# A change to a kernel

A Trainium2 kernel in raw Bass. Each change is traced through the code before it is run; then its result is given, and at the end why.

## The inputs

The reference program's inputs, by name, type and shape:

~~~text
x: float32 [8, 384, 32, 32]
L0_conv_qkvo_w: float32 [1536, 384, 1, 1]
L0_conv_qkvo_b: float32 [1536]
L0_conv_lepe_w: float32 [384, 1, 5, 5]
L0_conv_lepe_b: float32 [384]
L0_conv_proj_w: float32 [384, 384, 1, 1]
L0_conv_proj_b: float32 [384]
L1_conv_x_proj_weight: float32 [4, 44, 384]
L1_conv_dt_projs_weight: float32 [4, 384, 12]
L1_conv_dt_projs_bias: float32 [4, 384]
L1_conv_A_logs: float32 [1536, 16]
L1_conv_Ds: float32 [1536]
L1_conv_ln_weight: float32 [384]
L1_conv_ln_bias: float32 [384]
L2_conv_offset: float32 [48, 2]
L3_conv_wq: float32 [192, 384]
L3_conv_bq: float32 [192]
L3_conv_wk: float32 [192, 384]
L3_conv_bk: float32 [192]
L3_conv_wv: float32 [384, 384]
L3_conv_bv: float32 [384]
L3_conv_w_proj: float32 [384, 384]
L3_conv_b_proj: float32 [384]
L3_conv_bn_gamma: float32 [384]
L3_conv_bn_beta: float32 [384]
L3_conv_bn_mean: float32 [384]
L3_conv_bn_var: float32 [384]
L3_conv_w_se1: float32 [96, 384]
L3_conv_b_se1: float32 [96]
L3_conv_w_se2: float32 [384, 96]
L3_conv_b_se2: float32 [384]
~~~

## The kernel

This version passes the check below. Parts that the changes do not touch are left out, as marked.

~~~python
import numpy as np
import concourse.bass as bass
from concourse import mybir
from contextlib import ExitStack
F32 = mybir.dt.float32
ACT = mybir.ActivationFunctionType
ALU = mybir.AluOpType
AX = mybir.AxisListType
B, C, HH, WW = 8, 384, 32, 32
L = HH * WW
P = 128
NC = C // P
LB = L // P
HALF = 512
HEADS, HD = 12, 32
# ... lines 16 to 23 stand in the diff
SLOTS = 4
STEPS1 = K * NC * N
# ... lines 26 to 31 left out
SE = C // 4
# ... lines 33 to 35 left out
VEC = {n: i for i, n in enumerate(
    ["bq", "bk", "bv", "bo", "lepe_b", "proj_b", "D0", "D1", "D2", "D3", "ln_w", "ln_b",
     "dtb0", "dtb1", "dtb2", "dtb3", "bv3", "bproj3", "gamma", "beta", "mean", "var", "bse2"])}
NV = len(VEC)
DIRS = [(1, 0), (1, 1), (0, 0), (0, 1)]
# ... lines 41 to 48 stand in the diff
def slot_used(i):
    k, n = i // N, i % N
    return PER * k + NC * GN_ * (n // GN_) + (NC - 1) * GN_ + n % GN_
def scan_events(first, last):
# ... lines 53 to 60 left out
        for kind, lag, late in (("h", 1, 0.91), ("z", LAG, 0.92)):
# ... lines 62 to 77 left out
        for hf in range(2):
# ... lines 79 to 90 left out
        for kind, late in (("B", 1.0), ("C", 2.3)):
# ... lines 92 to 109 left out
def late_events():
    ev = [(0.5 + 1.6 * q, ("sh", q)) for q in range(6)]
# ... lines 112 to 126 left out
        at = 38.0 + u + (3.0 if u > 4 else 0.0)
# ... lines 128 to 130 left out
    for hf in range(2):
        for m in range(NC):
            at = 43.5 + 7.0 * hf + m
            ev += [(at, ("y3", NC * hf + m)), (at + 0.7, ("Y3", NC * hf + m))]
    ev += [(49.0, ("w3b",))] + [(53.3 + 0.7 * c, ("x3l", c)) for c in range(NC)]
    ev += [(54.1, ("p1",)), (54.5, ("p2",)), (55.1, ("p3",)), (55.5, ("p4",)), (56.1, ("p5",)), (56.3, ("p6",)),
# ... lines 137 to 142 stand in the diff
    ev += [(59.7 + 0.5 * i, ("qk", i)) for i in range(6)] + [(60.3 + 0.5 * i, ("Qk", i)) for i in range(6)]
# ... lines 144 to 169 stand in the diff
    ev += [(at + 3.3 + 0.5 * m, ("vo", m)) for m in range(NC)] + [(at + 3.9 + 0.5 * m, ("Vo", m)) for m in range(NC)]
    ev += [(at + 4.8, ("rg", 0)), (at + 5.0, ("rg", 1)), (at + 6.0, ("rg", 2))]
    ev += [(at + 6.1 + 0.5 * m, ("p0", m)) for m in range(NC)] + [(at + 6.7 + 0.5 * m, ("x1", m)) for m in range(NC)]
    ev += norm_events("scan", at + 8.0)
    return ev + [(at + 8.5 + 0.7 * c, ("x1s", c)) for c in range(NC)]
SCAN_KINDS = ("s", "a", "h", "z", "y", "m", "x", "d", "l", "t", "W", "K", "B", "C")
NORM_KINDS = ("ns", "nm", "nd", "nv", "ne", "nn")
EARLY = frozenset(e[0] for _, e in early_events() if e[0] not in NORM_KINDS)
LATE = frozenset(e[0] for _, e in late_events() if e[0] not in NORM_KINDS)
def in_order(*groups):
    out, reader, put_off = [], None, []
    for _, ev in sorted((pe for g in groups for pe in g), key=lambda pe: pe[0]):
        if ev[0] in "xd" and reader is not None:
# ... lines 183 to 189 stand in the diff
            reader, put_off = None, []
    return out
def is_late(ev):
    return ev[0] in LATE or (ev[0] in NORM_KINDS and ev[1] in ("blur", "attn3"))
# ... lines 194 to 200 stand in the diff
    seen = {("x", 0): 2, ("d", 0): 2 * NC if first else 2 * (NC - 1), ("x", 1): 0, ("d", 1): 0}
    out = []
    for ev in order:
        if ev[0] in "xd":
            out.append((side, None, None))
            side = None
# ... lines 207 to 211 left out
        elif ev == ("p2",) or (ev[0] in IN_BANK0 and ev[1] in IN_BANK0[ev[0]]):
            out.append((None, xs, ds))
            side, xs, ds = ev, None, None
        else:
# ... lines 216 to 233 stand in the diff
        ident = sb("ident", P)
        group_avg = sb("group_avg", NC * NC * P)
        vecs = sb("vecs", NV * NC)
        vec96 = sb("vec96", 5)
        lepe_w = sb("lepe_w", NC * 25)
# ... lines 239 to 258 left out
        K1 = 1024
        SIDE = 31 * K1
        R_ = sb("R", SIDE + 19840)
        ps = ctx.enter_context(nc.psum_tensor("ps", [P, 8, HALF], F32))
# ... lines 263 to 265 left out
        def side(at, words):
            return R_[:, SIDE + at:SIDE + at + words]
        def vec(name, c):
            i = VEC[name] * NC + c
            return vecs[:, i:i + 1]
        def banks(b):
            return ps[:, b:b + 2, :].rearrange("p b n -> p (b n)")
# ... lines 273 to 280 left out
        decay = [reg((21 + i) * K1, K1) for i in range(3)]
        state = [reg((24 + i) * K1, K1) for i in range(HELD)]
        xdbl = reg(30 * K1, K1)
        drive = banks(6)
        xa0 = chunks(side(3072, 3 * K1))
# ... lines 286 to 296 stand in the diff
        XA = chunks(side(15744, 3 * K1))
        XC = chunks(side(0, 3 * K1))
        ylast = blocks(side(3072, 3 * K1))
        gel = [side(6144 + c * K1, K1) for c in range(NC)]
        xn2 = chunks(side(3072, 3 * K1))
# ... lines 302 to 311 left out
        q3 = side(9216, 2 * K1).rearrange("p (c l) -> p c l", c=2)
# ... lines 313 to 321 left out
        nmx4, sums4, diff4 = (a[:, :].rearrange("p (r b f) -> p r b f", r=GH, b=LB) for a in (nmx, sums, diff))
# ... lines 323 to 370 left out
        s_ps = sem("scores_for_max", GROUPS0 * SB)
        s_max = sem("rowmax_ready", GROUPS0 * SB)
        s_sum = sem("half_sums_ready", GROUPS0 * SB)
        n_df = sem("max_differences_ready", GROUPS0)
        n_ex = sem("max_differences_exp", GROUPS0)
        n_l = sem("row_sums_ready", GROUPS0)
        n_ln = sem("row_logs_ready", GROUPS0)
        q2_in = sem("qk_moved", 16 * (4 + 8 * GROUPS0))
        mr_in = sem("maxrow_moved", 64 * GROUPS0)
# ... lines 380 to 391 stand in the diff
        vo_ps = sem("gate_projected", NC)
        vo_sb = sem("gate_evacuated", NC)
        r_sb = sem("gated_result_ready", NC)
        p0_ps = sem("proj0_in_psum", NC)
        x1 = sem("x1_ready", NC)
# ... lines 397 to 401 left out
        b_ld = [sem(f"b_row_loaded{i}", 16 * K * N // SLOTS) for i in range(SLOTS)]
        c_ld = [sem(f"c_row_loaded{i}", 16 * K * N // SLOTS) for i in range(SLOTS)]
# ... lines 404 to 462 left out
        block = ctx.enter_context(nc.Block())
        def img3(a, img):
            return a[img].rearrange("(c p) l -> p c l", p=P)
        def transposed(ap):
            return ap.rearrange("p (h w) -> p w h", w=WW)
# ... lines 468 to 474 stand in the diff
                              ("row_index", R_[:, 0:1]), ("col_row", R_[:, 32:64])]:
                sp.dma_start(dst, t[name]).then_inc(c_in.h, 16)
            with nc.allow_non_contiguous_dma(reason="48 offsets, once"):
                for q in range(4):
                    src = t["offset"][q * PG:(q + 1) * PG, :].rearrange("g d -> (g d)")
                    sp.dma_start(R_[32 * q:32 * q + 32, 64:64 + 2 * PG],
                                 src[None, :].to_broadcast([32, 2 * PG])).then_inc(c_in.h, 16)
                src = t["offset"].rearrange("g d -> (g d)")
                sp.dma_start(R_[:, 96:96 + 2 * POS], src[None, :].to_broadcast([P, 2 * POS])).then_inc(c_in.h, 16)
            def scan(img, kind, k, first=False):
                if kind == "W":
                    at = 64 * (k % 2)
                    sp.wait_ge(xd_sb.h, xd_sb.at(img, 2 * k + 2))
                    sp.dma_start(bc_d[k], xdbl[at:at + 2 * N, :]).then_inc(bc_st.h, 16)
                if kind == "K":
                    at = 64 * (k % 2) + 32
                    sp.wait_ge(bc_st.h, bc_st.at(img, 16 * (k + 1)))
                    sp.dma_start(w_dt[at:at + R, :], t["w_dt"][:, k * C:(k + 1) * C]).then_inc(wd_in.h, 16)
                if kind == "B":
# ... lines 494 to 496 left out
                    elif not first:
                        sp.wait_ge(b_sb.h, b_sb.at(img - 1, slot_used(i - SLOTS + K * N) + 1))
                    row = bc_d[i // N, i % N:i % N + 1, :]
                    sp.dma_start(rows_b[i % SLOTS], row.to_broadcast([P, L])).then_inc(b_ld[i % SLOTS].h, 16)
# ... lines 501 to 554 left out
            def early(img, kind, c=0, j=0, first=False):
# ... lines 556 to 563 left out
                if kind == "q2":
                    g = c
                    if g == 0:
                        sp.wait_ge(s_ps.h, s_ps.at(img, 1))
                        for pair in range(2):
# ... lines 569 to 578 stand in the diff
                    sp.wait_ge(n_row.h, n_row.at(img, g + 1))
                    for r in range(GH):
# ... lines 581 to 594 stand in the diff
                    sp.dma_start(img3(t["out"], img)[:, c, :], XA[:, c, :]).then_inc(x1_st.h, 16)
            for c in range(NC):
                early(0, "xa", c, first=None)
# ... lines 598 to 628 left out
        def _(pe):
            def group_mean(src, col):
                for m in range(NC):
                    near = [a for a in range(NC) if abs(a - m) < 2]
                    for a in near:
                        mm = pe.matmul(ps[:, 3, col + m:col + m + 1], ga[:, a, m, :], src[:, a:a + 1],
                                       start=a == near[0], stop=a == near[-1])
                return mm
            def project(dst, lhs, rhs, parts=P):
                for hf in range(2):
                    for c in range(NC):
                        mm = pe.matmul(dst[0:parts, hf * HALF:(hf + 1) * HALF], lhs[:, c], rhs(c, hf),
# ... lines 641 to 644 left out
            def turn_blocks(bank, src):
                for b in range(LB):
                    mm = pe.matmul(ps[:, bank + b // 4, (b % 4) * P:(b % 4 + 1) * P], src(b), ident[:, :],
                                   start=True, stop=True, is_transpose=True)
                return mm
# ... lines 650 to 654 left out
            def after_side(img, ev):
# ... lines 656 to 674 left out
                if kind == "vt":
                    pe.wait_ge(vt_sb.h, vt_sb.at(img + 1, n))
                if kind == "S":
# ... lines 678 to 683 stand in the diff
                    pe.wait_ge(vo_sb.h, vo_sb.at(img + 1, n))
                if kind == "p0":
                    pe.wait_ge(x1.h, x1.at(img + 1, n))
            def norm(img, kind, which):
                if which == "attn0" and kind == "nm":
                    pe.wait_ge(g0_stat.h, g0_stat.at(img, 1))
                    group_mean(gn0_t[:, 0:3], 0).then_inc(g0_mean.h, 1)
                if which == "attn0" and kind == "nv":
                    pe.wait_ge(g0_dev.h, g0_dev.at(img, 1))
                    group_mean(gn0_t[:, 16:19], 8).then_inc(g0_var.h, 1)
                if which == "scan" and kind == "nm":
                    pe.wait_ge(gu_stat.h, gu_stat.at(img, 1))
                    group_mean(gnu_t[:, 0:3], 0).then_inc(gu_mean.h, 1)
                if which == "scan" and kind == "nv":
                    pe.wait_ge(gu_dev.h, gu_dev.at(img, 1))
                    group_mean(gnu_t[:, 16:19], 8).then_inc(gu_var.h, 1)
                if which in ("blur", "attn3") and kind == "nm":
                    pe.wait_ge(gn_stat.h, gn_stat.at(img, 1 + (which == "attn3")))
                    group_mean(gn_t[:, 0:3], 0).then_inc(gn_mean.h, 1)
                if which in ("blur", "attn3") and kind == "nv":
                    pe.wait_ge(gn_dev.h, gn_dev.at(img, 1 + (which == "attn3")))
                    group_mean(gn_t[:, 16:19], 8).then_inc(gn_var.h, 1)
            def early(img, kind, a=0, j=0, scans=1, first=False):
# ... lines 707 to 710 left out
                if kind == "qk":
# ... lines 712 to 716 left out
                    project(banks(2 * (a % 2)), w0a[:, :, a * P:(a + 1) * P], rows_of(xa0)).then_inc(qk_ps.h, 1)
                if kind == "vt":
# ... lines 719 to 723 left out
                    for c in range(NC):
                        mm = pe.matmul(ps[:, b % 2, 0:C], xa0[:, c, b * P:(b + 1) * P], w0a[:, c, 2 * C:3 * C],
# ... lines 726 to 788 stand in the diff
                        pe.wait_ge(t_exp.h, t_exp.at(img, GROUPS0 * TB))
# ... lines 790 to 796 stand in the diff
                if kind == "p0":
# ... lines 798 to 800 left out
                    if m == 2:
                        pe.wait_ge(x1.h, x1.at(img, 1))
                    project(banks(2 * (m % 2)), wp0[:, :, m * P:(m + 1) * P], rows_of(heads)).then_inc(p0_ps.h, 1)
            wx = w_xproj[:, :].rearrange("p (c k r) -> p c k r", c=NC, k=K)
            def scan(img, kind, k, u=0, first=False):
# ... lines 806 to 809 left out
                if kind == "m":
                    c = u
                    pe.wait_ge(y_sb.h, y_sb.at(img, STEPS1 // 2 // GN_ - NC + c + 1))
                    turn_blocks(4, lambda b: ysum[:, b, c * P:(c + 1) * P]).then_inc(mg_ps.h, 1)
                    pe.wait_ge(mg_sb.h, mg_sb.at(img, c + 1))
                    turn_blocks(4, lambda b: turned[:, b * P:(b + 1) * P]).then_inc(mg_tp.h, 1)
                if kind == "x":
# ... lines 817 to 822 left out
                    for c in range(NC):
                        rhs = U[:, c, :]
                        rhs = transposed(rhs)[:, u * 16:u * 16 + 16, :] if cols else rhs[:, u * HALF:(u + 1) * HALF]
                        mm = pe.matmul(ps[0:XR, 0, :], wx[:, c, cols + 2 * back, :], rhs, start=c == 0, stop=c == NC - 1)
                    mm.then_inc(xd_ps.h, 1)
                if kind == "d":
                    c, hf = u // 2, u % 2
# ... lines 830 to 1000 left out
        def _(act):
            act.wait_ge(c_in.h, 16 * 14)
            act.activation(negA[:, :], negA[:, :], ACT.Exp).then_inc(pre_a.h, 1)
            act.wait_ge(pre_v.h, 1)
            for which, n in enumerate((PG, POS)):
                at = 1024 + which * 8192
                for lo, wide in [(at, n * 32)] + [(at + 2048 + 64 * j, n) for j in range(5)]:
                    act.activation(R_[:, lo:lo + wide], R_[:, lo:lo + wide], ACT.Exp, scale=-2.0).then_inc(pre_a.h, 1)
            act.wait_ge(pre_v.h, 3)
            def early(img, kind, a=0, j=0, scans=1, first=False):
                if kind == "Qk":
# ... lines 1012 to 1015 left out
                    if i < 3:
                        act.activation(q4[:, i, :], banks(2 * (i % 2)), ACT.Identity, bias=qb[:, i:i + 1], scale=SC0)\
                            .then_inc(qk_sb.h, 1)
                    else:
# ... lines 1020 to 1031 stand in the diff
                if kind == "N4":
# ... lines 1033 to 1062 stand in the diff
                    act.wait_ge(vo_ps.h, vo_ps.at(img, m + 1))
                    if m == 2:
                        act.wait_ge(r_sb.h, r_sb.at(img, 1))
                    act.activation(gate0[m % 2], banks(2 * (m % 2)), ACT.Identity, bias=vec("bo", m)).then_inc(vo_sb.h, 1)
            def scan(img, kind, k, u=0, first=False):
# ... lines 1068 to 1071 left out
                if kind == "x":
# ... lines 1073 to 1078 left out
                    act.activation(xdbl[at:at + XR, u * HALF:(u + 1) * HALF], ps[0:XR, 0, :], ACT.Copy).then_inc(xd_sb.h, 1)
                if kind == "d":
                    c, hf = u // 2, u % 2
# ... lines 1082 to 1085 left out
                    act.activation(dt[:, c, hf * HALF:(hf + 1) * HALF], ps[:, 0, :], ACT.Relu,
                                   bias=vec(f"dtb{cols + 2 * back}", c))
                    act.activation(part, ps[:, 0, :], ACT.Abs, bias=vec(f"dtb{cols + 2 * back}", c)).then_inc(dt_abs.h, 1)
                    act.drain()
                    act.activation(part, part, ACT.Exp, scale=-1.0)
                if kind == "l":
                    act.drain()
                    act.activation(dtu[:, u, :], dtu[:, u, :], ACT.Ln, bias=1.0).then_inc(dt_ln.h, 1)
# ... lines 1094 to 1114 left out
            def late(img, kind, u=0):
# ... lines 1116 to 1149 left out
                if kind == "Y3":
                    hf, m = u // NC, u % NC
                    act.wait_ge(y3_ps.h, y3_ps.at(img, u + 1))
                    act.activation(y3[:, m, hf * HALF:(hf + 1) * HALF], ps[:, 2 + m % 2, :], ACT.Identity,
                                   bias=vec("bv3", m), accum_out=se_t[:, u:u + 1]).then_inc(y3_sb.h, 1)
# ... lines 1155 to 1192 left out
        def _(pool):
# ... lines 1194 to 1197 left out
            def norm(img, which):
                if which == "attn0":
                    pool.wait_ge(g0_eps.h, g0_eps.at(img, 1))
                    pool.tensor_tensor(gn0_t[:, 32:35], gn0_t[:, 24:27], half_neg[:, 0:3], ALU.pow).then_inc(g0_rstd.h, 1)
                if which == "scan":
                    pool.wait_ge(gu_eps.h, gu_eps.at(img, 1))
                    pool.tensor_tensor(gnu_t[:, 32:35], gnu_t[:, 24:27], half_neg[:, 0:3], ALU.pow).then_inc(gu_rstd.h, 1)
# ... lines 1205 to 1210 stand in the diff
                    cols, back = DIRS[k]
                    pool.wait_ge(dt_sum.h, dt_sum.at(img, k * NC + c + 1))
# ... lines 1213 to 1216 left out
                    pool.tensor_tensor(d_out, d_in, u_in, ALU.mult).then_inc(dt_sb.h, 1)
                if kind == "h":
                    i, k, c, n = place(k)
                    slot = (k * N + n) % SLOTS
                    if c == 0:
                        pool.wait_ge(c_ld[slot].h, c_ld[slot].at(img, 16 * ((k * N + n) // SLOTS + 1)))
# ... lines 1223 to 1225 left out
                    pool.tensor_tensor(state[i % HELD], state[i % HELD], rows_c[slot], ALU.mult).then_inc(hc_sb.h, 1)
            def late(img, kind, u=0):
                if kind == "ln1":
                    pool.wait_ge(ln_st.h, ln_st.at(img, 1))
# ... lines 1230 to 1237 stand in the diff
            for ev in in_order(scan_events(True, False), early_events()):
                if ev[0] in "th":
# ... lines 1240 to 1251 stand in the diff
                if ev[0] in "th":
                    scan(B - 1 + ev[1], ev[0], *ev[2:])
                elif is_late(ev):
# ... lines 1255 to 1261 left out
        def _(v):
# ... lines 1263 to 1266 left out
            for which, (n, off) in enumerate(((PG, R_[:, 64:64 + 2 * PG].rearrange("p (g d) -> p g d", d=2)[:, :, 1]),
# ... lines 1268 to 1299 left out
                for j in range(5):
                    ins = v.tensor_tensor(taps[j], taps[j], taps[j], ALU.mult)
# ... lines 1302 to 1340 left out
            v.tensor_tensor(bvl, vec3("bv"), vec3("lepe_b"), ALU.add)
# ... lines 1342 to 1362 left out
            def normalize(dst, src, t):
                for c in range(NC):
                    ins = v.tensor_scalar(dst[:, c, :], src[:, c, :], t[:, 3 + c:4 + c], t[:, 32 + c:33 + c],
                                          ALU.subtract, ALU.mult)
                return ins
            def norm(img, kind, which):
                if which == "attn0":
                    if kind == "ns":
                        v.wait_ge(xa_in.h, xa_in.at(img, 16 * NC))
                        channel_stats(xa0, gn0_t).then_inc(g0_stat.h, 1)
                    if kind == "nd":
                        v.wait_ge(g0_mean.h, g0_mean.at(img, 1))
                        deviation(gn0_t).then_inc(g0_dev.h, 1)
                    if kind == "ne":
                        v.wait_ge(g0_var.h, g0_var.at(img, 1))
                        var_eps(gn0_t).then_inc(g0_eps.h, 1)
                    if kind == "nn":
                        v.wait_ge(g0_rstd.h, g0_rstd.at(img, 1))
                        normalize(xa0, xa0, gn0_t).then_inc(g0_out.h, 1)
                if which == "scan":
                    if kind == "ns":
                        v.drain()
                        channel_stats(XA, gnu_t).then_inc(gu_stat.h, 1)
                    if kind == "nd":
                        v.wait_ge(gu_mean.h, gu_mean.at(img, 1))
                        deviation(gnu_t).then_inc(gu_dev.h, 1)
                    if kind == "ne":
                        v.wait_ge(gu_var.h, gu_var.at(img, 1))
                        var_eps(gnu_t).then_inc(gu_eps.h, 1)
                    if kind == "nn":
                        v.wait_ge(gu_rstd.h, gu_rstd.at(img, 1))
                        normalize(U, XA, gnu_t).then_inc(gu_out.h, 1)
                if which in ("blur", "attn3"):
                    g = int(which == "attn3")
                    if kind == "ns":
                        v.drain()
                        channel_stats(XC, gn_t).then_inc(gn_stat.h, 1)
                    if kind == "nd":
                        v.wait_ge(gn_mean.h, gn_mean.at(img, g + 1))
                        deviation(gn_t).then_inc(gn_dev.h, 1)
                    if kind == "ne":
                        v.wait_ge(gn_var.h, gn_var.at(img, g + 1))
                        var_eps(gn_t).then_inc(gn_eps.h, 1)
                    if kind == "nn":
                        v.wait_ge(gn_rstd.h, gn_rstd.at(img, g + 1))
                        normalize((xn2, xn3)[g], XC, gn_t).then_inc(gn_out.h, 1)
# ... lines 1409 to 1411 left out
            def early(img, kind, a=0, j=0, scans=1):
                if kind in ("ns", "nd", "ne", "nn"):
                    norm(img, kind, a)
                if kind == "Vt":
                    v.wait_ge(vt_ps.h, vt_ps.at(img, a + 1))
                    v.tensor_copy(vT[:, a, :], ps[:, a % 2, 0:C]).then_inc(vt_sb.h, 1)
# ... lines 1418 to 1427 stand in the diff
                    v.drain()
                    v.tensor_tensor(diff4, nmax3[:, :, :, None].to_broadcast([P, GH, LB, 2]), nmx4, ALU.subtract)\
                        .then_inc(n_df.h, 1)
                if kind == "N3":
                    v.wait_ge(s_sum.h, s_sum.at(img, SB * (a + 1)))
# ... lines 1433 to 1435 left out
                    v.tensor_reduce(logs3, diff4, AX.X, ALU.add).then_inc(n_l.h, 1)
# ... lines 1437 to 1440 left out
                if kind == "M":
                    v.wait_ge(n_ps.h, n_ps.at(img, a + 1))
                    v.tensor_copy(nrow[:, :], ps[:, 0, 0:P]).then_inc(n_row.h, 1)
                if kind == "xn":
                    v.wait_ge(xb_in.h, xb_in.at(img, 16 * NC))
                    normalize(xn0, xn0, gn0_t).then_inc(g0_again.h, 1)
                if kind == "rg":
# ... lines 1448 to 1454 stand in the diff
                    m = a
                    if m == 0:
                        v.wait_ge(xr_in.h, xr_in.at(img, 16 * NC))
                    v.wait_ge(p0_ps.h, p0_ps.at(img, m + 1))
                    v.scalar_tensor_tensor(XA[:, m, :], banks(2 * (m % 2)), vec("proj_b", m), XA[:, m, :],
                                           ALU.add, ALU.add).then_inc(x1.h, 1)
            def scan(img, kind, k, u=0, first=False):
# ... lines 1462 to 1475 left out
                if kind == "s":
                    i, k, c, n = place(k)
                    slot = (k * N + n) % SLOTS
                    if c == 0:
                        v.wait_ge(b_ld[slot].h, b_ld[slot].at(img, 16 * ((k * N + n) // SLOTS + 1)))
# ... lines 1481 to 1652 left out
~~~

## The check

Each version is built for the chip and then run in the instruction-level simulator with its race detector on. The run must end, and the outputs must be finite and agree with the reference within bounds. A version can fail by a data race, a semaphore race, a deadlock, NaN or inf, wrong values, a read of memory that it has not written, or a refusal by the build. The simulator fills memory that was never written with NaN and refuses most reads of bytes that still belong to an earlier tile.

## Change 1, to the kernel above

~~~diff
--- before.py
+++ after.py
@@ -16,8 +16,9 @@
 SC0 = HD ** -0.5
 GH = 4
 GROUPS0 = HEADS // GH
-SB = 4 * LB
-TB = 2 * LB * (GH // 2)
+SB = 2 * LB * GH
+TB = 2 * LB * GH
+TAPS = 25
 K, R, N = 4, 12, 16
 XR = R + 2 * N
 GN_ = 4
@@ -41,8 +42,8 @@
 DIRS = [(1, 0), (1, 1), (0, 0), (0, 1)]
 PER = STEPS1 // K
 AHEAD = 1.25
-S_STEPS, N_STEPS, T_STEPS = 9, 3, 20
-DIAGS = 8
+S_FIRST, S_STEPS, T_STEPS, T_LAST = 12.0, 25.0, 28.0, 22.0
+DIAGS = 4
 def place(i):
     k, u = i // PER, i % PER
     return i, k, u // GN_ % NC, GN_ * (u // (NC * GN_)) + u % GN_
@@ -137,6 +138,18 @@
            (57.1, ("p7",))]
     ev += [(57.5 + 0.5 * m, ("f", m)) for m in range(NC)] + [(58.1 + 0.5 * m, ("fx", m)) for m in range(NC)]
     return ev + [(58.9 + 0.7 * c, ("out", c)) for c in range(NC)]
+def first_pass(g, at, steps, late_max, late_sum):
+    ev = []
+    for n in range(SB):
+        t = at + n * steps / SB
+        ev += [(t, ("S", SB * g + n)), (t + late_max, ("R", SB * g + n)), (t + late_sum, ("P", SB * g + n))]
+    ev += [(at + 3.0, ("q2", g))] + ([(at + 3.5, ("k2", 0))] if g == 0 else [])
+    at += steps + 0.4
+    return ev + [(at, ("N1", g)), (at + 0.02, ("N2", g)), (at + 0.7, ("N3", g)), (at + 0.72, ("N4", g)), (at + 1.4, ("N5", g)),
+                 (at + 1.45, ("N", g)), (at + 2.0, ("M", g)), (at + 2.1, ("mr", g)), (at + 2.15, ("tv", g)),
+                 (at + (2.2 if g == 0 else 3.0), ("pv", g))]
+def second_bank(a):
+    return 2 if a < (GROUPS0 - 1) * TB else (2, 0, 1)[a % TB % 3]
 def early_events():
     ev = [(53.0 + 0.6 * c, ("xa", c)) for c in range(NC)] + [(55.0 + 0.8 * j, ("w0", j)) for j in range(3)]
     ev += norm_events("attn0", 55.0)
@@ -144,26 +157,28 @@
     ev += [(62.6 + 0.3 * b, ("vt", b)) for b in range(LB)] + [(63.2 + 0.3 * b, ("Vt", b)) for b in range(LB)]
     ev += [(65.9, ("vz",))]
     at = 66.0
+    ev += first_pass(0, at, S_FIRST, 0.15, 0.32)
+    at += S_FIRST + 2.8
     for g in range(GROUPS0):
-        for n in range(SB):
-            t = at + n * S_STEPS / SB
-            ev += [(t, ("S", SB * g + n)), (t + 0.30, ("R", SB * g + n)), (t + 0.32, ("P", SB * g + n))]
-        ev += [(at + (3.0 if g == 0 else 0.3), ("q2", g))]
-        at += S_STEPS + 0.1
-        ev += [(at, ("N1", g)), (at + 0.02, ("N2", g)), (at + 0.7, ("N3", g)), (at + 0.72, ("N4", g)), (at + 1.5, ("N5", g)),
-               (at + 1.55, ("N", g)), (at + 2.0, ("M", g)), (at + 2.1, ("mr", g))]
-        ev += [(at + 0.3, ("tv", g)), (at + 0.4, ("pv", g))]
-        at += N_STEPS - 0.1
-        apart = T_STEPS / TB
+        last = g == GROUPS0 - 1
+        steps = T_LAST if last else T_STEPS
+        if not last:
+            ev += first_pass(g + 1, at + 0.4, S_STEPS, 0.35, 0.60)
+        apart = steps / TB
         for j in range(TB):
             t = at + apart * j
-            ev += [(t, ("T", TB * g + j)), (t + 0.02, ("E", TB * g + j))]
-            if j % 2:
-                ev += [(t + apart + 0.01, ("V", (TB * g + j) // 2))]
-        ev += [(at + 0.5 + 0.7 * j, ("dg", g, j)) for j in range(25)]
-        ev += [(at + 4 * apart + 0.7 * j + 0.3, ("dw", g, j)) for j in range(25)]
-        ev += [(at + T_STEPS + apart + 0.2, ("O", g))]
-        at += T_STEPS + 1
+            ev += [(t, ("T", TB * g + j)), (t + (1.0 if last else 0.5) * apart + 0.005, ("E", TB * g + j))]
+            if j % GH == GH - 1:
+                ev += [(t + 2.2 * apart, ("V", (TB * g + j) // GH))]
+        half = steps / 2
+        for hf in range(2):
+            for j in range(TAPS):
+                t = at + half * hf + 6.4 * apart + (half - 4 * apart) * j / TAPS
+                ev += [(t - 1.6, ("dg", g, TAPS * hf + j)), (t, ("dw", g, TAPS * hf + j))]
+            ev += [(at + half * (hf + 1) + 1.8 * apart, ("O", 2 * g + hf))]
+        at += steps + 0.2
+        ev += [(at, ("k2", g + 1))] if not last else []
+        at += 1.2
     ev += [(at - 0.3 + 0.5 * c, ("xb", c)) for c in range(NC)] + [(at + 1.1, ("wg",))]
     ev += [(at + 2.9 + 0.5 * c, ("xr", c)) for c in range(NC)]
     ev += [(at + 3.1, ("xn",))]
@@ -183,7 +198,7 @@
             put_off.append(ev)
             continue
         out.append(ev)
-        if ev[0] == "T" or (ev[0] == "S" and ev[1] % 2 == 0):
+        if (ev[0] == "T" and second_bank(ev[1]) == 0) or (ev[0] == "S" and ev[1] % 2 == 0):
             reader = ("E" if ev[0] == "T" else "P", ev[1])
         if ev == reader:
             out += put_off
@@ -194,7 +209,8 @@
 def is_early(ev):
     return ev[0] in EARLY or (ev[0] in NORM_KINDS and ev[1] in ("attn0", "scan"))
 IN_BANK0 = {"lt": (0, 2), "m2": (0, 2, 4), "q3": (0, 2), "v3": range(0, LB, 2), "s3": range(LB), "f": (0, 2),
-            "qk": (0, 2, 4), "vt": range(0, LB, 2), "S": range(0, GROUPS0 * SB, 2), "N": range(GROUPS0), "T": range(GROUPS0 * TB),
+            "qk": (0, 2, 4), "vt": range(0, LB, 2), "S": range(0, GROUPS0 * SB, 2), "N": range(GROUPS0), "tv": range(GROUPS0),
+            "T": [a for a in range(GROUPS0 * TB) if second_bank(a) == 0],
             "vo": (0, 2), "p0": (0, 2)}
 def bank0_users(order, first):
     side, xs, ds = None, None, None if first else (0, 2 * (NC - 1))
@@ -216,18 +232,18 @@
             out.append((None, None, None))
     return out
 class Signal:
-    def __init__(self, handle, per):
-        self.h, self.per = handle, per
+    def __init__(self, handle, per, first):
+        self.h, self.per, self.first = handle, per, first
     def at(self, img, n):
-        return img * self.per + (n + 1)
+        return img * self.per + (n + self.first)
 def build(nc, t):
     ctx = ExitStack()
     with ctx:
         def sb(name, cols, parts=P):
             return ctx.enter_context(nc.sbuf_tensor(name, [parts, cols], F32))
         signals = []
-        def sem(name, per):
-            s = Signal(ctx.enter_context(nc.semaphore(name)), per)
+        def sem(name, per, first=1):
+            s = Signal(ctx.enter_context(nc.semaphore(name)), per, first)
             if per:
                 signals.append(s)
             return s
@@ -286,11 +302,11 @@
         w0a = chunks(side(12288, NC * 3 * C))
         k4, q4, vT = chunks(side(0, 3 * K1)), chunks(side(6144, 3 * K1)), blocks(side(15744, 3 * K1))
         heads = chunks(side(9216, 3 * K1))
-        pT = [side(at, K1).rearrange("p (j q) -> p j q", j=2) for at in (3072, 4096, 5120, 12288)]
-        q2 = [[side(at, K1) for at in pair] for pair in ((10240, 11264), (6144, 11264), (6144, 7168))]
+        pT = [side(at + HALF * j, HALF) for at in (3072, 4096, 5120, 12288) for j in range(2)]
+        q2 = [[side(at, K1) for at in pair] for pair in ((10240, 11264), (0, 6144), (1024, 7168))]
         k2 = [side(13312, K1), side(18816, K1)]
         vpad = side(14336, 36 * 36)
-        diag = [[side(6144 + K1 * g + P * i, P) for i in range(DIAGS)] for g in range(GROUPS0)]
+        diag = [[side(9216 + K1 * g + HALF + P * i, P) for i in range(DIAGS)] for g in range(GROUPS0)]
         xn0 = chunks(side(6144, 3 * K1))
         wo0, wp0 = chunks(side(3072, NC * C)), chunks(side(3072 + NC * C, NC * C))
         gate0 = [side(12288, K1), side(13312, K1)]
@@ -380,12 +396,12 @@
         n_sb = sem("negmax_ready", GROUPS0)
         n_ps = sem("negmax_turned", GROUPS0)
         n_row = sem("maxrow_ready", GROUPS0)
-        t_ps = sem("scoresT_ready", GROUPS0 * TB)
-        t_exp = sem("probsT_ready", GROUPS0 * TB)
-        pv_ps = sem("products_done", GROUPS0 * TB // 2)
-        dg_sb = sem("tap_diagonal_ready", 25 * GROUPS0)
-        dg_ps = sem("tap_summed", 25 * GROUPS0)
-        o_sb = sem("heads_ready", GROUPS0)
+        t_ps = sem("scoresT_ready", GROUPS0 * TB, 401)
+        t_exp = sem("probsT_ready", GROUPS0 * TB, 401)
+        pv_ps = sem("products_done", GROUPS0 * TB // GH)
+        dg_sb = sem("tap_diagonal_ready", 2 * TAPS * GROUPS0)
+        dg_ps = sem("tap_summed", 2 * TAPS * GROUPS0)
+        o_sb = sem("heads_ready", 2 * GROUPS0)
         vz_sb = sem("padding_zeroed", 1)
         lv_ps = sem("v_transposed", NC)
         lv_sb = sem("v_padded", NC)
@@ -468,7 +484,7 @@
         @block.sync
         def _(sp):
             for s in signals:
-                sp.sem_inc(s.h, 1)
+                sp.sem_inc(s.h, s.first)
             for name, dst in [("ident", ident[:, :]), ("group_avg", group_avg[:, :]), ("vecs", vecs[:, :]),
                               ("vec96", vec96[0:QC3, :]), ("lepe_w", lepe_w[:, :]), ("A_logs", negA[:, :]),
                               ("w_xproj", w_xproj[:, :]),
@@ -569,10 +585,16 @@
                             for row in (HD, HD + 64):
                                 sp.dma_start(k2[pair][row:row + 1, :], ones[0:LB, :]).then_inc(q2_in.h, 16)
                     else:
-                        sp.wait_ge(pv_ps.h, pv_ps.at(img, 2 * LB * g))
+                        sp.wait_ge(t_ps.h, t_ps.at(img, TB * (g - 1) + 1))
                     for r in range(GH):
                         rows = slice(64 * (r % 2), 64 * (r % 2) + HD)
                         sp.dma_start(q2[g][r // 2][rows, :], q4[HD * r:HD * r + HD, g, :]).then_inc(q2_in.h, 16)
+                if kind == "k2":
+                    g = c
+                    if g:
+                        sp.wait_ge(t_ps.h, t_ps.at(img, TB * g))
+                    for r in range(GH):
+                        rows = slice(64 * (r % 2), 64 * (r % 2) + HD)
                         sp.dma_start(k2[r // 2][rows, :], k4[HD * r:HD * r + HD, g, :]).then_inc(q2_in.h, 16)
                 if kind == "mr":
                     g = c
@@ -581,14 +603,14 @@
                         row = 64 * (r % 2) + HD
                         sp.dma_start(q2[g][r // 2][row:row + 1, :], nrow[HD * r:HD * r + LB, :]).then_inc(mr_in.h, 16)
                 if kind == "xb":
-                    sp.wait_ge(pv_ps.h, pv_ps.at(img, GROUPS0 * TB // 2))
+                    sp.wait_ge(pv_ps.h, pv_ps.at(img, GROUPS0 * TB // GH))
                     sp.dma_start(xn0[:, c, :], img3(t["x"], img)[:, c, :]).then_inc(xb_in.h, 16)
                 if kind == "wg":
-                    sp.wait_ge(pv_ps.h, pv_ps.at(img, GROUPS0 * TB // 2))
+                    sp.wait_ge(pv_ps.h, pv_ps.at(img, GROUPS0 * TB // GH))
                     sp.dma_start(wo0, t["w_qkvo"][:, :, 3 * C:4 * C]).then_inc(wb_in.h, 16)
                     sp.dma_start(wp0, t["w_proj0"]).then_inc(wb_in.h, 16)
                 if kind == "xr":
-                    sp.wait_ge(pv_ps.h, pv_ps.at(img, GROUPS0 * TB // 2))
+                    sp.wait_ge(pv_ps.h, pv_ps.at(img, GROUPS0 * TB // GH))
                     sp.dma_start(XA[:, c, :], img3(t["x"], img)[:, c, :]).then_inc(xr_in.h, 16)
                 if kind == "x1s":
                     sp.wait_ge(x1.h, x1.at(img, c + 1))
@@ -678,6 +700,8 @@
                     pe.wait_ge(s_sum.h, s_sum.at(img + 1, n))
                 if kind == "N":
                     pe.wait_ge(n_row.h, n_row.at(img + 1, n))
+                if kind == "tv":
+                    pe.wait_ge(lv_sb.h, lv_sb.at(img + 1, n))
                 if kind == "T":
                     pe.wait_ge(t_exp.h, t_exp.at(img + 1, n))
                 if kind == "vo":
@@ -726,63 +750,60 @@
                                        start=c == 0, stop=c == NC - 1)
                     mm.then_inc(vt_ps.h, 1)
                 if kind == "S":
-                    g, qc, hf, pair = a // SB, a % SB // 4, a % 4 // 2, a % 2
+                    g, qc, hf, r = a // SB, a % SB // 8, a % 8 // 4, a % 4
                     if a == 0:
                         pe.wait_ge(qk_sb.h, qk_sb.at(img, 6))
                         pe.wait_ge(vt_sb.h, vt_sb.at(img, LB))
-                    if a >= 2:
+                    if a % SB >= 2:
                         pe.wait_ge(s_sum.h, s_sum.at(img, a - 1))
-                    if a % SB == 0 and g:
-                        pe.wait_ge(t_exp.h, t_exp.at(img, TB * g))
-                    if a % SB == 1 and g:
-                        pe.wait_ge(o_sb.h, o_sb.at(img, g))
-                    for r in (2 * pair, 2 * pair + 1):
-                        mm = pe.matmul(ps[:, r, :], q4[HD * r:HD * r + HD, g, qc * P:(qc + 1) * P],
-                                       k4[HD * r:HD * r + HD, g, hf * HALF:(hf + 1) * HALF], start=True, stop=True)
-                    mm.then_inc(s_ps.h, 1)
+                    elif g:
+                        pe.wait_ge(lv_sb.h, lv_sb.at(img, g))
+                    pe.matmul(ps[:, a % 2, :], q4[HD * r:HD * r + HD, g, qc * P:(qc + 1) * P],
+                              k4[HD * r:HD * r + HD, g, hf * HALF:(hf + 1) * HALF], start=True, stop=True).then_inc(s_ps.h, 1)
                 if kind == "N":
                     pe.wait_ge(n_sb.h, n_sb.at(img, a + 1))
                     pe.matmul(ps[:, 0, 0:P], negm[:, :], ident[:, :], start=True, stop=True, is_transpose=True)\
                         .then_inc(n_ps.h, 1)
                 if kind == "T":
-                    g, kb, qh, pair = a // TB, a % TB // 4, a % 4 // 2, a % 2
-                    bank = 0 if scans else 4 * (a % 2)
-                    if a % TB == 0:
+                    g, qh, kb, r, n = a // TB, a % TB // 32, a % 32 // 4, a % 4, a % TB
+                    if n == 0:
                         pe.wait_ge(n_row.h, n_row.at(img, g + 1))
                         pe.wait_ge(q2_in.h, q2_in.at(img, 16 * (4 + 8 * (g + 1))))
                         pe.wait_ge(mr_in.h, mr_in.at(img, 64 * (g + 1)))
-                    if scans and a:
+                    if second_bank(a) == 2 and g < GROUPS0 - 1:
+                        if a:
+                            pe.wait_ge(t_exp.h, t_exp.at(img, a))
+                    elif n == 0:
                         pe.wait_ge(t_exp.h, t_exp.at(img, a))
-                    if not scans and a >= 2:
-                        pe.wait_ge(t_exp.h, t_exp.at(img, a - 1))
-                    for j in range(2):
-                        rows = slice(64 * j, 64 * j + HD + 1)
-                        mm = pe.matmul(ps[:, bank + j, :], k2[pair][rows, kb * P:(kb + 1) * P],
-                                       q2[g][pair][rows, qh * HALF:(qh + 1) * HALF], start=True, stop=True)
-                    mm.then_inc(t_ps.h, 1)
+                    elif n < 3:
+                        pe.wait_ge(lv_sb.h, lv_sb.at(img, NC))
+                    else:
+                        pe.wait_ge(t_exp.h, t_exp.at(img, a - 2))
+                    rows = slice(64 * (r % 2), 64 * (r % 2) + HD + 1)
+                    pe.matmul(ps[:, second_bank(a), :], k2[r // 2][rows, kb * P:(kb + 1) * P],
+                              q2[g][r // 2][rows, qh * HALF:(qh + 1) * HALF], start=True, stop=True).then_inc(t_ps.h, 1)
                 if kind == "V":
-                    g, kb, qh = a // (2 * LB), a % (2 * LB) // 2, a % 2
-                    if kb == 0 and qh == 0:
-                        pe.wait_ge(lv_sb.h, lv_sb.at(img, g + 1))
-                    pe.wait_ge(t_exp.h, t_exp.at(img, 2 * a + 2))
+                    g, qh, kb = a // (2 * LB), a // LB % 2, a % LB
+                    if kb == 0 and a:
+                        pe.wait_ge(o_sb.h, o_sb.at(img, a // LB))
+                    pe.wait_ge(t_exp.h, t_exp.at(img, GH * a + GH))
                     for r in range(GH):
-                        mm = pe.matmul(ps[HD * r:HD * r + HD, 2 + qh, :], vT[:, kb, P * g + HD * r:P * g + HD * r + HD],
-                                       pT[(2 * a + r // 2) % 4][:, r % 2, :], start=kb == 0, stop=kb == LB - 1,
-                                       skip_group_check=True)
+                        mm = pe.matmul(ps[HD * r:HD * r + HD, 3, :], vT[:, kb, P * g + HD * r:P * g + HD * r + HD],
+                                       pT[(GH * a + r) % 8], start=kb == 0, stop=kb == LB - 1, skip_group_check=True)
                     mm.then_inc(pv_ps.h, 1)
                 if kind == "dw":
-                    m = a
+                    m, hf, tap = a, j // TAPS, j % TAPS
                     vp = vpad.rearrange("p (h w) -> p h w", w=36)
-                    pe.wait_ge(dg_sb.h, dg_sb.at(img, 25 * m + j + 1))
-                    for hf in range(2):
-                        win = vp[:, j // 5 + 16 * hf:j // 5 + 16 * hf + 16, j % 5:j % 5 + WW]
-                        mm = pe.matmul(ps[:, 2 + hf, :], diag[m][j % DIAGS], win, start=False, stop=False,
-                                       skip_group_check=True)
-                    mm.then_inc(dg_ps.h, 1)
+                    if j == 0:
+                        pe.wait_ge(lv_sb.h, lv_sb.at(img, m + 1))
+                    pe.wait_ge(dg_sb.h, dg_sb.at(img, 2 * TAPS * m + j + 1))
+                    win = vp[:, tap // 5 + 16 * hf:tap // 5 + 16 * hf + 16, tap % 5:tap % 5 + WW]
+                    pe.matmul(ps[:, 3, :], diag[m][j % DIAGS], win, start=False, stop=False, skip_group_check=True)\
+                        .then_inc(dg_ps.h, 1)
                 if kind == "tv":
                     m = a
-                    pe.wait_ge(s_sum.h, s_sum.at(img, SB * (m + 1)))
-                    turn_blocks(2, lambda b: vT[:, b, m * P:(m + 1) * P]).then_inc(lv_ps.h, 1)
+                    pe.wait_ge(n_row.h, n_row.at(img, m + 1))
+                    turn_blocks(0, lambda b: vT[:, b, m * P:(m + 1) * P]).then_inc(lv_ps.h, 1)
                 if kind == "vo":
                     m = a
                     if m == 0:
@@ -790,7 +811,7 @@
                         pe.wait_ge(g0_again.h, g0_again.at(img, 1))
                         pe.wait_ge(wb_in.h, wb_in.at(img, 32))
                     if m == 1:
-                        pe.wait_ge(o_sb.h, o_sb.at(img, NC))
+                        pe.wait_ge(o_sb.h, o_sb.at(img, 2 * NC))
                     if m == 2:
                         pe.wait_ge(vo_sb.h, vo_sb.at(img, 1))
                     project(banks(2 * (m % 2)), wo0[:, :, m * P:(m + 1) * P], rows_of(xn0)).then_inc(vo_ps.h, 1)
@@ -1020,12 +1041,10 @@
                         act.activation(k4[:, i - 3, :], banks(2 * (i % 2)), ACT.Identity, bias=vec("bk", i - 3))\
                             .then_inc(qk_sb.h, 1)
                 if kind == "P":
-                    g, qc, hf, pair = a // SB, a % SB // 4, a % 4 // 2, a % 2
+                    qc, hf, r = a % SB // 8, a % 8 // 4, a % 4
                     act.wait_ge(s_max.h, s_max.at(img, a + 1))
-                    for r in (2 * pair, 2 * pair + 1):
-                        ins = act.activation(ps[:, r, :], ps[:, r, :], ACT.Exp, bias=nmx4[:, r, qc, hf:hf + 1],
-                                             accum_out=sums4[:, r, qc, hf:hf + 1])
-                    ins.then_inc(s_sum.h, 1)
+                    act.activation(ps[:, a % 2, :], ps[:, a % 2, :], ACT.Exp, bias=nmx4[:, r, qc, hf:hf + 1],
+                                   accum_out=sums4[:, r, qc, hf:hf + 1]).then_inc(s_sum.h, 1)
                 if kind == "N2":
                     act.wait_ge(n_df.h, n_df.at(img, a + 1))
                     act.activation(diff[:, :], diff[:, :], ACT.Exp).then_inc(n_ex.h, 1)
@@ -1033,30 +1052,22 @@
                     act.wait_ge(n_l.h, n_l.at(img, a + 1))
                     act.activation(logs[:, :], logs[:, :], ACT.Ln).then_inc(n_ln.h, 1)
                 if kind == "O":
-                    act.wait_ge(pv_ps.h, pv_ps.at(img, 2 * LB * (a + 1)))
-                    act.activation(heads[:, a, :], banks(2), ACT.Copy).then_inc(o_sb.h, 1)
-                if kind == "dg":
-                    m = a
-                    if j == 0:
-                        act.wait_ge(q2_in.h, q2_in.at(img, 16 * (4 + 8 * (m + 1))))
-                    if j >= DIAGS:
-                        act.wait_ge(dg_ps.h, dg_ps.at(img, 25 * m + j - DIAGS + 1))
-                    act.activation(diag[m][j % DIAGS], ident[:, :], ACT.Copy, scale=lepe_w[:, m * 25 + j:m * 25 + j + 1])\
-                        .then_inc(dg_sb.h, 1)
+                    g, qh = a // 2, a % 2
+                    act.wait_ge(pv_ps.h, pv_ps.at(img, LB * (a + 1)))
+                    act.activation(heads[:, g, qh * HALF:(qh + 1) * HALF], ps[:, 3, :], ACT.Copy).then_inc(o_sb.h, 1)
                 if kind == "E":
-                    bank = 0 if scans else 4 * (a % 2)
                     act.wait_ge(t_ps.h, t_ps.at(img, a + 1))
-                    if a >= 4:
-                        act.wait_ge(pv_ps.h, pv_ps.at(img, (a - 4) // 2 + 1))
-                    act.activation(pT[a % 4].rearrange("p j q -> p (j q)"), banks(bank), ACT.Exp).then_inc(t_exp.h, 1)
+                    if a >= 8:
+                        act.wait_ge(pv_ps.h, pv_ps.at(img, (a - 8) // GH + 1))
+                    act.activation(pT[a % 8], ps[:, second_bank(a), :], ACT.Exp).then_inc(t_exp.h, 1)
                 if kind == "pv":
                     m = a
                     act.wait_ge(lv_ps.h, lv_ps.at(img, m + 1))
                     act.wait_ge(vz_sb.h, vz_sb.at(img, 1))
                     if m:
-                        act.wait_ge(dg_ps.h, dg_ps.at(img, 25 * m))
+                        act.wait_ge(dg_ps.h, dg_ps.at(img, 2 * TAPS * m))
                     inner = vpad.rearrange("p (h w) -> p h w", w=36)[:, 2:34, 2:34]
-                    act.activation(inner, banks(2).rearrange("p (h w) -> p h w", w=WW), ACT.Identity, bias=vec("bv", m))\
+                    act.activation(inner, banks(0).rearrange("p (h w) -> p h w", w=WW), ACT.Identity, bias=vec("bv", m))\
                         .then_inc(lv_sb.h, 1)
                 if kind == "Vo":
                     m = a
@@ -1205,6 +1216,14 @@
                 if which in ("blur", "attn3"):
                     pool.wait_ge(gn_eps.h, gn_eps.at(img, 1 + (which == "attn3")))
                     pool.tensor_tensor(gn_t[:, 32:35], gn_t[:, 24:27], half_neg[:, 0:3], ALU.pow).then_inc(gn_rstd.h, 1)
+            def diagonal(img, m, j):
+                if j >= DIAGS:
+                    pool.wait_ge(dg_ps.h, dg_ps.at(img, 2 * TAPS * m + j - DIAGS + 1))
+                elif j == 0:
+                    pool.wait_ge(t_ps.h, t_ps.at(img, TB * m + 1))
+                tap = m * TAPS + j % TAPS
+                pool.tensor_tensor(diag[m][j % DIAGS], ident[:, :], lepe_w[:, tap:tap + 1].to_broadcast([P, P]), ALU.mult)\
+                    .then_inc(dg_sb.h, 1)
             def scan(img, kind, k, u=0, next_drive=True):
                 if kind == "t":
                     c = u
@@ -1230,8 +1249,11 @@
                     pool.tensor_tensor(ln_t[:, 16:24], ln_t[:, 24:32], half_neg[:, 0:8], ALU.pow).then_inc(ln_r.h, 1)
                 if kind == "ne":
                     norm(img, u)
-            norm(0, "attn0")
-            norm(0, "scan")
+            for ev in in_order(early_events()):
+                if ev[0] == "ne":
+                    norm(0, ev[1])
+                if ev[0] == "dg":
+                    diagonal(0, *ev[1:])
             for ev in in_order(first_scan_events()):
                 if ev[0] == "t":
                     scan(0, ev[0], *ev[2:])
@@ -1240,12 +1262,16 @@
                     scan(ev[1], ev[0], *ev[2:])
                 elif ev[0] == "ne":
                     norm(1, ev[1])
+                elif ev[0] == "dg":
+                    diagonal(1, *ev[1:])
             with pool.Fori(1, B - 1) as img:
                 for ev in in_order(scan_events(False, False), late_events(), early_events()):
                     if ev[0] in "th":
                         scan(img + ev[1], ev[0], *ev[2:])
                     elif is_early(ev) and ev[0] == "ne":
                         norm(img + 1, ev[1])
+                    elif ev[0] == "dg":
+                        diagonal(img + 1, *ev[1:])
                     elif is_late(ev):
                         late(img - 1, *ev[0:2])
             for ev in in_order(scan_events(False, True), late_events()):
@@ -1418,10 +1444,9 @@
                 if kind == "vz":
                     v.memset(vpad, 0.0).then_inc(vz_sb.h, 1)
                 if kind == "R":
-                    qc, hf, pair = a % SB // 4, a % 4 // 2, a % 2
+                    qc, hf, r = a % SB // 8, a % 8 // 4, a % 4
                     v.wait_ge(s_ps.h, s_ps.at(img, a + 1))
-                    v.tensor_reduce(nmx4[:, 2 * pair:2 * pair + 2, qc, hf], ps[:, 2 * pair:2 * pair + 2, :], AX.X, ALU.max,
-                                    negate=True).then_inc(s_max.h, 1)
+                    v.tensor_reduce(nmx4[:, r, qc, hf:hf + 1], ps[:, a % 2, :], AX.X, ALU.max, negate=True).then_inc(s_max.h, 1)
                 if kind == "N1":
                     v.wait_ge(s_max.h, s_max.at(img, SB * (a + 1)))
                     v.tensor_reduce(nmax3, nmx4, AX.X, ALU.min)
@@ -1448,7 +1473,7 @@
                     m = a
                     v.drain()
                     v.wait_ge(vo_sb.h, vo_sb.at(img, m + 1))
-                    v.wait_ge(o_sb.h, o_sb.at(img, m + 1))
+                    v.wait_ge(o_sb.h, o_sb.at(img, 2 * m + 2))
                     v.scalar_tensor_tensor(heads[:, m, :], heads[:, m, :], bvl[:, m:m + 1], gate0[m % 2], ALU.add, ALU.mult)\
                         .then_inc(r_sb.h, 1)
                 if kind == "x1":
~~~

### Trace

1. Hunks in diff order.
 - Constants: SB = 2*8*4 = 64 (was 32), TB = 64 (was 32), TAPS = 25, DIAGS 8 to 4.
 - Schedule: new `first_pass`, `second_bank`; `early_events` overlaps the scores of group g+1 with T/V/dw of group g; new events `k2`, per-half `dw`, per-half `O`.
 - `in_order`, `IN_BANK0`: T counts as a bank 0 user only where `second_bank` is 0; `tv` becomes one.
 - `Signal.first`, 401 for `t_ps` and `t_exp`.
 - Side layout: `pT` is 8 buffers of 512 words; `q2[1]` is at 0 and 6144, `q2[2]` at 1024 and 7168; `diag` is at 9216+1024g+512.
 - Semaphore totals of `pv_ps`, `dg_sb`, `dg_ps`, `o_sb`.
 - SP: `q2`/`k2` split, waits on `t_ps`.
 - PE: S in banks 0/1, T in bank 2 (or 2,0,1), V and dw in bank 3, `tv` in banks 0,1.
 - ACT: P, O, E, `pv`; `dg` leaves ACT.
 - Pool: new `diagonal`.
 - Vector: R on one bank, `rg` waits `2 * m + 2`.

2. Signal offset. `sp.sem_inc(s.h, s.first)` and `at` returning `img * per + (n + first)` both use 401 for these two. For img 0, n 0 the wait value is 401, met by the initial increment; n = 1 needs 402. The others keep 1. Consistent.

3. S and banks 0/1. a = 0 waits `qk_sb` at 6 and `vt_sb` at 8. a = 2 waits `s_sum` 1, so P(0) has left bank 0; a = 63 waits 62, so P(61) has left bank 1. For g = 1, a = 64 and 65 wait `lv_sb` 1, which is `pv` 0 having read banks 0 and 1. R(a) precedes P(a) through `s_max`, so each bank has one user at a time.

4. q2 and k2 overwrites. q2[1] lies over k4 chunk 0 (0..1023) and q4 chunk 0 (6144..7167). Their readers are S of group 0 and the moves of q2/k2 of group 0. SP waits `t_ps` at 64*0+1; T(0) itself waits `q2_in` at 16*12 (4 ones, 4 q2, 4 k2) and `n_row`, which follows S of group 0. For g = 1, k2 waits `t_ps` 64, the last T of group 0 done. T(64) waits 16*20, every move issued up to then, since q2 of group 2 waits T(128)'s predecessor count 65. Closed by `sp.wait_ge(t_ps.h, t_ps.at(img, TB * (g - 1) + 1))`.

5. T, E and pT. T(a) in bank 2 waits `t_exp` a, so E(a-1) is done. The last group takes banks 2,0,1: n = 0 waits all earlier E; n = 1, 2 wait `lv_sb` 3; n = 3 waits `t_exp` a-2, which is E(a-3), the previous user of that bank. E(8) waits `pv_ps` 1, and V(0) used pT 0..3; E(12) waits 2. These agree.

6. Pool diagonals. `ident` and `lepe_w` with `diag` are all SBUF, and the output is fp32, so Pool does not touch PSUM. j = 4 waits `dg_ps` 1, the release of slot 0. j = 0 waits `t_ps` 64m+1; diag[1] at 10752 sits inside q2[0][0] (10240..11263), whose reader T of group 0 is over by then. diag[2] at 11776 sits in q2[0][1], also finished.

7. V, dw and O share bank 3. The order on PE is by event time; with a = apart and half = 32a:
 - V for j%4 == 3 is at `t + 2.2 * apart`: first at 3a+2.2a = 5.2a, last of half 0 (j = 31) at 31a+2.2a = 33.2a.
 - dw is at `6.4 * apart + (half - 4 * apart) * j / TAPS`: j = 0 at 6.4a, j = 23 at 6.4a+28a*0.92 = 32.16a, j = 24 at 6.4a+26.88a = 33.28a.
 - O is at 32a+1.8a = 33.8a on ACT.
 The first dw follows V's `start=kb == 0`, which is right. Does the last dw come before the last V? No: 33.28a is later than 33.2a. With T_STEPS 28, a = 0.4375: V at 14.525, dw tap 24 at 14.56, O at 14.79. With T_LAST 22, a = 0.34375: 11.4125, 11.44, 11.61875. The same holds in half 1, each plus 32a. `in_order` puts off only x and d events, so PE issues V(7) and then dw tap 24.

8. What does O wait for? `act.wait_ge(pv_ps.h, pv_ps.at(img, LB * (a + 1)))`. For a = 0 that is count 8, incremented by V(7). Tap 24 increments `dg_ps` instead, and O has no wait on `dg_ps`. So after V(7) completes, ACT may read `ps[:, 3, :]` while PE's dw 24 accumulates into bank 3.

9. Could another ACT wait close it? Just before O, ACT runs E(33) at 33.5a+0.005, waiting `t_ps` of T(33), which PE issues at 33.0a, before dw 24. T(34) is at 34a, and E(34) comes after O. P events of the next group near 14.56 to 14.79 wait on S events 0.60 earlier, hence S at 13.96 to 14.19, also before the dw. In the last group no first pass runs. Scan x and d reads on ACT could incidentally fall in between, but nothing ties one into every such window of six halves. `pv` waits `dg_ps` 50, but sits at at0+28.8, while O of half 1 is at 28+0.7875 = 28.7875, earlier. No printed line orders dw 24 before O.

10. Comparison with the old schedule: a = 0.625, last dw at 2.5+16.8+0.3 = 19.6, last V at 31a+a+0.01 = 20.01. The last V came after every dw, so `pv_ps` covered both. The new times reverse that pair.

11. Second collision of the same pair: O with qh = 1 writes `heads[:, g, 512:1024]`, at 9216+1024g+512, exactly the four diag slots. dw j = 49 reads slot 49%4 = 1 with no order against that write. Were the dw to read late, its diagonal would be overwritten data.

12. The next half's V start waits `o_sb` at a//LB, so it is safe after O. `tv` waits `n_row`, so bank 0 is evacuated; `pv` reads banks(0) and writes `vpad` after `dg_ps` 50m, which does include tap 24. `rg` waits `o_sb` 2m+2. Nothing more found there.

13. Weighing: the missing order recurs in every half of every group, with PE writing bank 3 while ACT may read it. The Trainium skill's PSUM page says two engines on one bank and quadrant at once collide, and a semaphore on one matmul says nothing about a later one. Wrong values (a tap lost) could follow, but the unordered access is met first. The forecast is a data race between dw of tap 24 and O.

Verdict before the run: it fails with a data race (chance of passing: 6 in 100).

### Result

The version failed with a data race.

~~~text
PsumBankConflict: PSUM bank conflict (core 0): Activation READ(ps) and the earlier PE WRITE(ps) both use PSUM bank 3, partitions 0-31, and nothing orders them: the earlier instruction is PE instruction #275 and engine Activation is only synchronized with PE instructions through #274.
Prior Instruction I-2139 :  PE Matmult wait:S[tap_diagonal_ready]>=26 out=[dt.float32@ps_set+1536:[[4096, 128], [1, 512]]] in=[dt.float32@R_set+46228:[[51584, 128], [36, 16], [1, 32]], dt.float32@R_set+41472:[[51584, 128], [1, 128]]] start_tensor_calc=False stop_tensor_calc=False tile_size=(128, 128) tile_position=(0, 0)  update:S[tap_summed]++1
Current Instruction I-15761 : ACT Activation wait:S[products_done]>=9 out=[dt.float32@R_set+40960:[[51584, 128], [1, 512]]] in=[dt.float32@ps_set+1536:[[4096, 128], [1, 512]], 0, 1, 0] func=ActivationFunctionType.Copy  update:S[heads_ready]++1
~~~

## Trying a fix

Steps 7 to 9 found this fault. PE #275 is `dw` tap 24, with `tap_diagonal_ready` at 26 (25 diagonals plus the initial 1). ACT's `O` waits `products_done` at 9, eight V increments plus 1, hence only PE #274. The new wait for 25 taps per half also closes step 11.

~~~diff
--- before.py
+++ after.py
@@ -1055,4 +1055,5 @@
                     g, qh = a // 2, a % 2
                     act.wait_ge(pv_ps.h, pv_ps.at(img, LB * (a + 1)))
+                    act.wait_ge(dg_ps.h, dg_ps.at(img, TAPS * (a + 1)))
                     act.activation(heads[:, g, qh * HALF:(qh + 1) * HALF], ps[:, 3, :], ACT.Copy).then_inc(o_sb.h, 1)
                 if kind == "E":
~~~

For a = 0 to 5, `O` now waits for 25 to 150 taps of its image, within the total `2 * TAPS * GROUPS0`. So the accumulation in bank 3 and the diagonal reads precede `O`. Tap 24 stands at 33.28 apart and `O` at 33.8, so the wait points backwards in the schedule. The main risk is a fault hidden so far, such as a scan event between `tv` and `pv`, which now share bank 0 use. Chance of passing: 85 in 100.

The patched version deadlocked.

~~~text
DeadlockException: Deadlock detected!
simulate(): machine quiescent with 9 timeline(s) still parked — deadlock:
  Core 0: PE waits for ACT, ACT waits for PE.
  The program has branches, so an instruction said to be still to come may never run.
  Core 0: PE is stuck at I-5766 (EventSemaphore, just before kernel.py:857): v_padded (Sem160) is 6 and must be >= 7. ACT I-17763 (Activation, kernel.py:1071) would add 1, but comes 8 instructions after I-17751, where ACT is stuck; 3 more instructions would add to it.
  Core 0: ACT is stuck at I-17751 (Activation, kernel.py:1098): dt_in_psum (Sem179) is 19 and must be >= 20. PE I-5767 (Matmult, kernel.py:857) would add 1, but comes 1 instruction after I-5766, where PE is stuck; 53 more instructions would add to it.
[cut]
~~~

### A second try, on top of the first

The bank 3 race is gone; a deadlock that it hid now shows. `v_padded` is 6, likely 1 + 3 of image 0 + 2 of image 1, so PE holds a scan matmul for `pv` 2 of image 1. ACT stands in the scan's d read, where `dt_in_psum` is 19 and 20 is wanted; PE would add that one right behind its wait. The `pv` increment comes 8 ACT instructions later. Change 1 moved `tv` to bank 0 and listed it in `IN_BANK0`, yet `in_order` holds x and d back only for S and T. For g > 0 the window runs from 2.15 to 3.0, long enough for a d. The repair must keep x and d out of it: `pv` becomes a reader, and `tv` moves to 2.95, so that anything put off moves by 0.05 only. An earlier `pv` would precede the last taps.

~~~diff
--- before.py
+++ after.py
@@ -147,5 +147,6 @@
     at += steps + 0.4
     return ev + [(at, ("N1", g)), (at + 0.02, ("N2", g)), (at + 0.7, ("N3", g)), (at + 0.72, ("N4", g)), (at + 1.4, ("N5", g)),
-                 (at + 1.45, ("N", g)), (at + 2.0, ("M", g)), (at + 2.1, ("mr", g)), (at + 2.15, ("tv", g)),
+                 (at + 1.45, ("N", g)), (at + 2.0, ("M", g)), (at + 2.1, ("mr", g)),
+                 (at + (2.15 if g == 0 else 2.95), ("tv", g)),
                  (at + (2.2 if g == 0 else 3.0), ("pv", g))]
 def second_bank(a):
@@ -201,4 +202,6 @@
         if (ev[0] == "T" and second_bank(ev[1]) == 0) or (ev[0] == "S" and ev[1] % 2 == 0):
             reader = ("E" if ev[0] == "T" else "P", ev[1])
+        if ev[0] == "tv":
+            reader = ("pv", ev[1])
         if ev == reader:
             out += put_off
~~~

Every engine takes its order from `in_order`, so a put-off x or d follows `pv` on PE and ACT alike, and the cycle cannot form at `tv`. The new `tv` time still follows `M` and the last tap, and precedes the next group's T, which starts 0.6 after `pv`. Dependents of a put-off d inside the 0.05 window would be misordered, which is unlikely. Another hidden fault in the left-out scan schedule remains the larger risk. Chance of passing: 82 in 100.

The patched version passed the check.

The run confirms both repairs together in the simulator; the patched version was not run on a chip. The first run reached a new message past the race, so the `dg_ps` wait is borne out, while the two hunks of the second patch were not tested apart. It cures both faults. `tv` of groups 1 and 2 gives up its earlier start. The second try's "An earlier `pv` would precede the last taps" holds only for a move of more than 0.24: the last tap stands at 28.56 and `pv` at 28.8. "Every engine takes its order from `in_order`" rests partly on left-out lines. `in_order` leaves `qk` and `Qk` open alike.

## Why change 1 failed

Two engines in one PSUM bank and quadrant must be ordered, by the message and the Trainium skill's PSUM page. Before the change the last awaited `V` stood behind every tap. A chip could be harmed: where such accesses overlap in time they raise an error and spoil the data read, and `O` could also copy heads lacking the tap's full sum (not run).

The second rule: a PE wait for an ACT evacuation closes a cycle if ACT must first read a PE result issued behind that wait. Before, `tv` used banks 2 and 3, and no x or d waited for `pv`.

The trace in hindsight. The forecast was right. Steps 7 and 8 decided it. Step 4 is false in "T(128)'s predecessor count 65": count 65 is T(64) itself, and the closing still holds. Step 9 is false for the last group in "Just before O, ACT runs E(33)": there E(33) comes at 34a + 0.005, after `O` at 33.8a, and E(32) is the one before. Step 9 also leaned on left-out scan lines; the first message settles that doubt for half 0 of the first image. Step 11's second collision was not reported by a run; in the patched version `O` of half 1 waits for 50 taps, which include j = 49. Step 12 looked at `tv` and `pv` for overwrites but not for a scan d between them, so the deadlock went unforeseen.

To carry over. When event times set an engine's issue order and a reader waits on one kind of producer only, compute the last time of every other producer into that PSUM bank. Any that falls behind the awaited one is unordered with the reader unless another wait covers it. When an event moves into a bank that scan events also use, check too the scan events that can fall between it and its evacuation: where PE holds such an event until the evacuation, the evacuating engine must not have to wait for that event's result first.
